# A change to a kernel

A Trainium2 kernel in Tile for eight cores. Each change is traced through the code before it is run; then its result is given, and at the end why.

## The inputs

From the reference program:

~~~python
kernel_name = 'mk_xattn_seq_d1_seqx_r2_13e2b8'
_drawn_inputs = setup_float32
def setup_float32(seed: int=0):
    np.random.seed(seed)
    _w = jnp.asarray
    def _rec_inputs():
        import jax
        import jax.numpy as jnp
        _rk = jax.random.key(0)
        x = -0.0002928 + 1 * jax.random.normal(jax.random.fold_in(_rk, 1), (8, 1024, 512), jnp.float32)
        _lenS = 1024 - jax.random.randint(jax.random.fold_in(_rk, 7), (8,), 0, max(1, 1024 // 4) + 1, jnp.int32)
        _lenS2 = 64 - jax.random.randint(jax.random.fold_in(_rk, 8), (8,), 0, max(1, 64 // 4) + 1, jnp.int32)
        _ctx_1024P = jax.random.normal(jax.random.fold_in(_rk, 11), (8, 16, 512), jnp.float32)
        _ctx_1024c = jax.random.dirichlet(jax.random.fold_in(_rk, 511), 0.3 * jnp.ones((16,), jnp.float32), (8, 64))
        _ctx_1024t = jnp.einsum('bsk,bkd->bsd', _ctx_1024c, _ctx_1024P)
        _ctx_1024t = _ctx_1024t * jax.lax.rsqrt(jnp.mean(jnp.square(_ctx_1024t)) + 1e-12) * 0.953939
        ctx_1024 = -1.39393e-06 + 0.999914 * (_ctx_1024t + 0.3 * jax.random.normal(jax.random.fold_in(_rk, 611), (8, 64, 512), jnp.float32))
        return (x, ctx_1024)
    x, ctx_1024 = _rec_inputs()
    def _L0_xattn_setup():
        import jax, jax.numpy as jnp
        import numpy as np
        D_MODEL = 512
        NUM_HEADS = 16
        D_K = D_MODEL // NUM_HEADS
        LN_EPS = 1e-05
        key = jax.random.key(0)
        ks = jax.random.split(key, 9)
        B, S = (2, 1024)
        scale = 1.0 / np.sqrt(D_MODEL)
        return {'query': jax.random.normal(ks[0], (B, S, D_MODEL), jnp.float32), 'key': jax.random.normal(ks[1], (B, S, D_MODEL), jnp.float32), 'value': jax.random.normal(ks[2], (B, S, D_MODEL), jnp.float32), 'w_q': jax.random.normal(ks[3], (D_MODEL, D_MODEL), jnp.float32) * scale, 'w_k': jax.random.normal(ks[4], (D_MODEL, D_MODEL), jnp.float32) * scale, 'w_v': jax.random.normal(ks[5], (D_MODEL, D_MODEL), jnp.float32) * scale, 'w_o': jax.random.normal(ks[6], (D_MODEL, D_MODEL), jnp.float32) * scale, 'b_o': jnp.zeros((D_MODEL,), jnp.float32), 'ln_gamma': jnp.ones((D_MODEL,), jnp.float32), 'ln_beta': jnp.zeros((D_MODEL,), jnp.float32)}
    _L0_xattn_all = _L0_xattn_setup()
    _L0_xattn_in = {k: v for k, v in _L0_xattn_all.items() if k in ('w_q', 'w_k', 'w_v', 'w_o', 'b_o', 'ln_gamma', 'ln_beta')}
    del _L0_xattn_all
    return {'x': x, 'ctx_1024': ctx_1024, 'L0_xattn_w_q': _L0_xattn_in['w_q'], 'L0_xattn_w_k': _L0_xattn_in['w_k'], 'L0_xattn_w_v': _L0_xattn_in['w_v'], 'L0_xattn_w_o': _L0_xattn_in['w_o'], 'L0_xattn_b_o': _L0_xattn_in['b_o'], 'L0_xattn_ln_gamma': _L0_xattn_in['ln_gamma'], 'L0_xattn_ln_beta': _L0_xattn_in['ln_beta']}
def setup_float32(seed=0):
    import zlib
    import numpy as np
    out = dict(_drawn_inputs(seed))
    spreads = {'L0_xattn_b_o': (0.0, 0.1),
     'L0_xattn_ln_gamma': (1.0, 0.2),
     'L0_xattn_ln_beta': (0.0, 0.1)}
    factors = {}
    for name, (base, spread) in spreads.items():
        noise = np.random.default_rng([zlib.crc32(name.encode()), seed]).standard_normal(out[name].shape)
        drawn = base * np.exp(spread * noise) if base else spread * noise
        out[name] = jnp.asarray(drawn.astype(out[name].dtype))
    for name, factor in factors.items():
        out[name] = (out[name] * factor).astype(out[name].dtype)
    return out
def setup_inputs():
    return {k: jnp.asarray(v).astype(jnp.bfloat16) for k, v in setup_float32(0).items()}
~~~

## The kernel

This version passes the check below.

~~~python
from concourse import mybir, bass
from concourse.libnrt import PhysicalAddress, get_dma_mask_from_physical, logical_to_physical_core_id
from concourse.kernels.custom_comms.mesh import tile_mesh_allgather_device
from concourse.masks import make_identity
BF = mybir.dt.bfloat16
F32 = mybir.dt.float32
ALU = mybir.AluOpType
ACTF = mybir.ActivationFunctionType
ET = mybir.EngineType
NT = 8
EARLY = (1, 4, 5)
ORDER = (1, 4, 5, 2, 3, 6, 7)
SCALE = 1.0 / (32.0 ** 0.5)
WARM = 5
WARM2 = 2
FW = 16
RC_LO, RC_HI = 1e-20, 1e20
ALL_OK = 8 * 128 * NT * 16
def input_shard_spec():
    c = ("core_a", "core_b", "hbm")
    return {"x": (c, None, None), "ctx_1024": (c, None, None)}
def kernel(tc, ins, outs):
    nc = tc.nc
    x, ctx_in, out = ins["x"], ins["ctx_1024"], outs[0]
    wq, wk, wv, wo = (ins["L0_xattn_w_" + k] for k in "qkvo")
    b_o, gam, bet = ins["L0_xattn_b_o"], ins["L0_xattn_ln_gamma"], ins["L0_xattn_ln_beta"]
    outv = out.rearrange("b (j p) d -> p b j d", p=128)
    mm = nc.tensor.matmul
    PS = bass.MemoryType.PSUM
    with (
        tc.sbuf_pool(name="const", bufs=1) as cp,
        tc.sbuf_pool(name="work", bufs=3) as wp,
        tc.tile_pool(name="tp", bufs=2, space=PS) as tpp,
        tc.tile_pool(name="mmp", bufs=2, space=PS) as mmp,
        tc.tile_pool(name="scp", bufs=2, space=PS) as scp,
        tc.tile_pool(name="avp", bufs=1, space=PS) as avp,
    ):
        cnat = cp.tile([64, 512], BF, name="cnat")
        wT = {k: cp.tile([128, 4, 512], BF, name="wT" + k) for k in "qkvo"}
        xTr = cp.tile([128, 4, 768], BF, name="xTr")
        xt = [cp.tile([128, 2, 512], BF, name=f"x{i}") for i in range(4)]
        xv = x[0].rearrange("(j p) d -> p j d", p=128)
        bb = cp.tile([128, 512], BF, name="bb")
        gb = cp.tile([128, 512], BF, name="gb")
        be = cp.tile([128, 512], BF, name="be")
        def xload(s):
            nc.scalar.dma_start(out=xt[s][:], in_=xv[:, 2 * s:2 * s + 2, :])
        xload(0)
        for k, w in (("q", wq), ("k", wk), ("v", wv), ("o", wo)):
            nc.sync.dma_start_transpose(out=wT[k][:], in_=w[:])
        nc.sync.dma_start_transpose(out=xTr[:], in_=x[0, 256:1024, :])
        nc.scalar.dma_start(out=cnat[:], in_=ctx_in[0])
        nc.scalar.dma_start(out=bb[:], in_=b_o[:].partition_broadcast(128))
        nc.scalar.dma_start(out=gb[:], in_=gam[:].partition_broadcast(128))
        nc.scalar.dma_start(out=be[:], in_=bet[:].partition_broadcast(128))
        for i in range(1, 4):
            xload(i)
        ident = cp.tile([128, 128], BF, name="ident")
        make_identity(nc, ident[:])
        nc.scalar.preload_act_table_set("natural_log_exp_and_others")
        warm = cp.tile([128, 512], BF, name="warm")
        nc.vector.memset(warm[:], 0.0)
        epst = cp.tile([128, 1], F32, name="epst")
        nc.vector.memset(epst[:], 1e-5)
        def warmup(n):
            wps = mmp.tile([128, 512], F32, tag="mm", name="wps")
            for _ in range(n):
                mm(wps[:], lhsT=warm[:, 0:128], rhs=warm[:], start=True, stop=True)
        KB = cp.tile([128, 4, 2, 2, 64], BF, name="KB")
        nc.vector.memset(KB[:], 0.0)
        VB = cp.tile([128, 8, 66], BF, name="VB")
        nc.vector.memset(VB[:], 0.0)
        nc.vector.memset(VB[0:64, :, 32:33], 1.0)
        nc.vector.memset(VB[64:128, :, 65:66], 1.0)
        cT = cp.tile([128, 4, 2, 64], BF, name="cT")
        x01 = [cp.tile([128, 4, 128], BF, name=f"xT{i}") for i in range(2)]
        xT = [t[:] for t in x01] + [xTr[:, :, i * 128:(i + 1) * 128] for i in range(6)]
        QT = [cp.tile([128, 4, 128], BF, name=f"QT{i}") for i in range(NT)]
        EE = [cp.tile([128, 8, 128], BF, name=f"E{i}") for i in range(NT)]
        cxT = [cp.tile([128, 4, 128], BF, name=f"cxT{i}") for i in range(NT)]
        DR = cp.tile([128, NT, 16], F32, name="DR")
        xb = [cp.tile([128, 512], F32, name=f"xb{j}") for j in range(NT)]
        ob = [cp.tile([128, 512], BF, name=f"ob{i}") for i in range(NT)]
        every = [cp.tile([128, 7, 512], BF, name=f"ev{i}") for i in range(NT)]
        ones = cp.tile([128, 1], BF, name="ones")
        nc.vector.memset(ones[:], 1.0)
        fmine = cp.tile([1, FW], F32, name="fmine")
        nc.vector.memset(fmine[:], 0.0)
        fall = cp.tile([1, 8, FW], F32, name="fall")
        fsum = cp.tile([1, 1], F32, name="fsum")
        fint = cp.tile([1, 1], mybir.dt.int32, name="fint")
        vcopy, acopy = nc.vector.tensor_copy, nc.scalar.copy
        def do_c():
            t = tpp.tile([128, 4, 64], BF, tag="tp", name="tpc")
            for c in range(4):
                nc.tensor.transpose(t[:, c, :], cnat[:, c * 128:(c + 1) * 128], ident[0:64, 0:64])
            vcopy(cT[:, :, 0, :], t[:])
            acopy(cT[:, :, 1, :], t[:])
        def do_K():
            kp = mmp.tile([128, 4, 64], F32, tag="mm", name="kp")
            for m in range(4):
                for c in range(4):
                    mm(kp[:, m, :], lhsT=wT["k"][:, c, m * 128:(m + 1) * 128], rhs=cT[:, c, 0, :], start=(c == 0), stop=(c == 3))
            for g in range(4):
                (vcopy if g % 2 else acopy)(KB[32 * g:32 * g + 32, :, g // 2, g % 2, :], kp[32 * g:32 * g + 32, :, :])
        def do_V():
            vp = mmp.tile([128, 8, 2, 32], F32, tag="mm", name="vp")
            for c in range(4):
                mm(vp[:], lhsT=cT[:, c, :, :], rhs=wT["v"][:, c, :], start=(c == 0), stop=(c == 3))
            vcopy(VB[0:64, :, 0:32], vp[0:64, :, 0, :])
            acopy(VB[64:128, :, 33:65], vp[64:128, :, 1, :])
        def do_A(j, eng):
            t = tpp.tile([128, 4, 128], BF, tag="tp", name="tpx")
            for c in range(4):
                nc.tensor.transpose(t[:, c, :], xt[j // 2][:, j % 2, c * 128:(c + 1) * 128], ident[:])
            eng(x01[j][:], t[:])
        def do_B(j, eng):
            p = mmp.tile([128, 4, 128], F32, tag="mm", name="qp")
            for m in range(4):
                for c in range(4):
                    mm(p[:, m, :], lhsT=wT["q"][:, c, m * 128:(m + 1) * 128], rhs=xT[j][:, c, :], start=(c == 0), stop=(c == 3))
            eng(QT[j][:], p[:])
        def do_C(j):
            for h in range(2):
                p = scp.tile([128, 4, 128], F32, tag="sc", name="sp")
                for k in range(4):
                    mm(p[:, k, :], lhsT=KB[:, 2 * h + k // 2, k % 2, :, :], rhs=QT[j][:, 2 * h + k // 2, :], start=True, stop=True)
                nc.scalar.activation(EE[j][:, 4 * h:4 * h + 4, :], p[:], ACTF.Exp, scale=SCALE)
        cxs, tpe, ops, ys, mvs, rss, zs = {}, {}, {}, {}, {}, {}, {}
        def do_D(j):
            cx = cxs[j] = wp.tile([128, 2, 8, 32], BF, name="cx")
            a = avp.tile([128, 2, 512], F32, tag="av", name="av")
            for t in range(8):
                mm(a[:, t // 4, (t % 4) * 66:(t % 4 + 1) * 66], lhsT=EE[j][:, t, :], rhs=VB[:, t, :], start=True, stop=True)
            av = a[:, :, 0:264].rearrange("p b (h d) -> p b h d", d=33)
            r = DR[:, j].rearrange("p (b h) -> p b h", b=2)
            nc.vector.reciprocal(r, av[:, :, :, 32])
            nc.vector.tensor_tensor(cx[:], av[:, :, :, 0:32], r.unsqueeze(3).to_broadcast([128, 2, 8, 32]), op=ALU.mult)
        def do_E(j, eng):
            t = tpe[j] = tpp.tile([128, 4, 128], BF, tag="tp", name="tpcx")
            cxf = cxs[j].rearrange("p b h d -> p (b h d)")
            for m in range(4):
                nc.tensor.transpose(t[:, m, :], cxf[:, m * 128:(m + 1) * 128], ident[:])
            eng(cxT[j][:], t[:])
        def do_F(j, half=None):
            if half in (0, None):
                ops[j] = mmp.tile([128, 512], F32, tag="mm", name="op")
            for m in range(4) if half is None else (0, 1) if half == 0 else (2, 3):
                mm(ops[j][:], lhsT=cxT[j][:, m, :], rhs=wT["o"][:, m, :], start=(m == 0), stop=(m == 3))
        def do_Y(j):
            y = ys[j] = wp.tile([128, 512], F32, name="y")
            nc.vector.tensor_tensor(y[:], ops[j][:], xb[j][:], op=ALU.add)
        def do_S(j):
            do_S1(j)
            do_S2(j)
        def do_S1(j):
            st = wp.tile([128, 6], F32, name="st")
            nc.vector.bn_stats(st[:], ys[j][:])
            mv = mvs[j] = wp.tile([128, 2], F32, name="mv")
            nc.vector.bn_aggr(mv[:], st[:])
        def do_S2(j):
            mv = mvs[j]
            rs = rss[j] = wp.tile([128, 1], F32, name="rs")
            nc.scalar.activation(rs[:], mv[:, 1:2], ACTF.Ln, bias=epst[:])
            nc.scalar.activation(rs[:], rs[:], ACTF.Exp, scale=-0.5)
        def do_Z1(j):
            z = zs[j] = wp.tile([128, 512], BF, name="z")
            nc.vector.tensor_scalar(z[:], ys[j][:], mvs[j][:, 0:1], rss[j][:], op0=ALU.subtract, op1=ALU.mult)
        def do_Z2(j, ge=None, ae=None, send=True):
            z = zs[j]
            (ge or nc.vector).tensor_tensor(z[:], z[:], gb[:], op=ALU.mult)
            (ae or nc.vector).tensor_tensor(ob[j][:], z[:], be[:], op=ALU.add)
            if send:
                do_send(j)
        def do_xb(j):
            nc.gpsimd.tensor_tensor(xb[j][:], xt[j // 2][:, j % 2, :], bb[:], op=ALU.add)
        do_xb(0)
        do_xb(1)
        for k, t in enumerate([wT[w][0:1, 3, 511:512] for w in "qkvo"] + [xTr[0:1, 3, 767:768]]):
            nc.gpsimd.tensor_copy(fall[:, k, 0:1], t)
        cc_cm = tc.collective(replica_groups=[list(range(8))], shared_outs=[e[:] for e in every] + [fall[:]], sems=2 * NT + 1)
        cc = cc_cm.__enter__()
        def do_send(i):
            src = ob[i][:]
            for arm in tc.SwitchCoreId([ET.Pool, ET.SP], n=256):
                r = arm.logical % 8
                lg0 = (arm.logical - r) % 128
                me = arm.pa.phys
                if r != 0:
                    tp_ = logical_to_physical_core_id(lg0, arm.node_id_4, trn_type="TRN2")
                    pa = PhysicalAddress.from_phys(tp_, arm.node_id_4)
                    mask = get_dma_mask_from_physical(me, tp_)
                    g = 0 if r in EARLY else 1
                    dst = every[i][:, ORDER.index(r)]
                    cc.remote_dma(dst, src, remote_sem=cc.sems[2 * i + g], pid=pa.pnc, routing_id=pa.rid, dma_engine_mask=mask)
                else:
                    if i == 0:
                        cc.wait_entry_barrier(synchronizes=[e[:] for e in every])
                    tot = [0, 0]
                    for q in range(1, 8):
                        sp = logical_to_physical_core_id(lg0 + q, arm.node_id_4, trn_type="TRN2")
                        tot[0 if q in EARLY else 1] += bin(get_dma_mask_from_physical(sp, me)).count("1")
                    ev = every[i]
                    nc.sync.dma_start(out=outv[:, 0, i, :], in_=src)
                    cc.wait_inc(cc.sems[2 * i], tot[0], acquire=[ev[:, 0:3]])
                    nc.sync.dma_start(out=outv[:, 1, i, :], in_=ev[:, 0])
                    nc.sync.dma_start(out=outv[:, 4:6, i, :], in_=ev[:, 1:3])
                    cc.wait_inc(cc.sems[2 * i + 1], tot[1], acquire=[ev[:, 3:7]])
                    for k in range(2):
                        nc.sync.dma_start(out=outv[:, 2 + 4 * k:4 + 4 * k, i, :], in_=ev[:, 3 + 2 * k:5 + 2 * k])
        finc = []
        def do_flag():
            drf = DR.rearrange("p j h -> p (j h)")
            ok = cp.tile([128, NT * 16], F32, name="ok")
            okc = cp.tile([128, 1], F32, name="okc")
            okb = cp.tile([128, 1], BF, name="okb")
            nc.vector.tensor_scalar(ok[:], drf, RC_HI, None, op0=ALU.is_lt)
            nc.vector.scalar_tensor_tensor(ok[:], drf, RC_LO, ok[:], op0=ALU.is_gt, op1=ALU.mult, accum_out=okc[:])
            vcopy(okb[:], okc[:])
            fp = tpp.tile([1, 1], F32, tag="tp", name="fp")
            mm(fp[:], lhsT=okb[:], rhs=ones[:], start=True, stop=True)
            vcopy(fmine[:, 0:1], fp[:])
            finc.append(cc.remote_dma_broadcast_einops(fall[:], fmine[:], remote_sem=cc.sems[2 * NT], repeat="R p f -> S p R f"))
        def do_safe():
            mine = nc.dram_tensor("safe_mine", [1024, 512], BF)
            full = nc.dram_tensor("safe_full", [8, 1024, 512], BF)
            for j in range(NT):
                for h in range(2):
                    p = scp.tile([128, 8, 64], F32, tag="sc", name="sps")
                    for m in range(2):
                        mm(p[:, 4 * m:4 * m + 4, :], lhsT=QT[j][:, 2 * h + m, :], rhs=KB[:, 2 * h + m, :, :, :], start=True, stop=True)
                    mx = wp.tile([128, 8], F32, name="mx")
                    nc.vector.tensor_reduce(mx[:], p[:], axis=mybir.AxisListType.X, op=ALU.max)
                    e = wp.tile([128, 8, 64], F32, name="y")
                    nc.vector.tensor_tensor(e[:], p[:], mx.unsqueeze(2).to_broadcast([128, 8, 64]), op=ALU.subtract)
                    eb = wp.tile([128, 512], BF, name="cx")
                    nc.scalar.activation(eb[:], e.rearrange("p h k -> p (h k)"), ACTF.Exp, scale=SCALE)
                    t = tpp.tile([128, 4, 128], BF, tag="tp", name="tpe")
                    for k in range(4):
                        nc.tensor.transpose(t[:, k, :], eb[:, k * 128:(k + 1) * 128], ident[:])
                    vcopy(EE[j][:, 4 * h:4 * h + 4, :], t[:])
                do_D(j)
                do_E(j, vcopy)
                do_F(j)
                do_Y(j)
                do_S(j)
                do_Z1(j)
                do_Z2(j, send=False)
                nc.sync.dma_start(out=mine[j * 128:(j + 1) * 128, :], in_=ob[j][:])
            tile_mesh_allgather_device(tc, full[:], mine[:], replica_groups=[list(range(8))])
            nc.sync.dma_start(out=out[:], in_=full[:])
        gp = nc.gpsimd
        with tc.manual_schedule(engines={ET.PE, ET.Activation, ET.DVE}):
            warmup(WARM)
            do_A(0, vcopy)
            do_A(1, acopy)
            do_c()
            warmup(WARM2)
            do_B(0, vcopy)
            do_B(1, acopy)
            do_K()
            do_C(0)
            do_V()
            do_C(1)
            do_xb(2)
            do_D(0)
            do_D(1)
            do_E(0, acopy)
            do_F(0)
            do_Y(0)
            do_S(0)
            do_E(1, acopy)
            do_B(2, acopy)
            do_F(1)
            do_Z1(0)
            do_Z2(0)
            do_Y(1)
            do_S(1)
            do_C(2)
            do_B(3, acopy)
            pend = [1]
            for j in range(2, NT):
                if j + 1 < NT:
                    do_xb(j + 1)
                do_D(j)
                for i in pend:
                    do_Z1(i)
                    do_Z2(i, gp, gp)
                pend = []
                if j + 1 < NT:
                    do_C(j + 1)
                if j == NT - 1:
                    do_F(j - 1, 0)
                elif j > 2:
                    do_F(j - 1)
                    do_Y(j - 1)
                    do_S1(j - 1)
                if j + 2 < NT:
                    do_B(j + 2, acopy)
                do_E(j, acopy)
                if 2 < j < NT - 1:
                    do_S2(j - 1)
                    pend = [j - 1]
            do_F(6, 1)
            do_F(7)
            do_Y(6)
            do_S(6)
            do_Y(7)
            do_S1(7)
            do_Z1(6)
            do_Z2(6)
            do_S2(7)
            do_flag()
            do_Z1(7)
            do_Z2(7)
        cc.wait_inc(cc.sems[2 * NT], finc[0], acquire=[fall[:]])
        cc_cm.__exit__(None, None, None)
        nc.vector.tensor_reduce(fsum[:], fall[:, :, 0:1].rearrange("p r f -> p (r f)"), axis=mybir.AxisListType.X, op=ALU.add)
        nc.vector.tensor_copy(fint[:], fsum[:])
        total = nc.values_load(fint[0:1, 0:1], min_val=0, max_val=ALL_OK)
        with tc.If(total != ALL_OK, preferred_fallthrough_block=False):
            do_safe()
~~~

## The check

Each version is built for the chip and then run in the instruction-level simulator with its race detector on. The run must end, and the outputs must be finite and agree with the reference within bounds. A version can fail by a data race, a semaphore race, a deadlock, NaN or inf, wrong values, a read of memory that it has not written, or a refusal by the build. The simulator fills memory that was never written with NaN and refuses most reads of bytes that still belong to an earlier tile. Tile gives a tile its slot at its first write; tiles of one tag take their slots in the order in which the code first writes them, while other ready work may be reordered; a deadlock over slots is found when the kernel is built. The race detector takes semaphore waits and drains, with what follows from them, as order. Queue order serves between TensorE's matmuls and transposes, except in the row-tile case below; on another engine it does not order a compute instruction's write after an earlier compute instruction's read, whatever the distance. It also counts as data races, when nothing orders them, two engines on one PSUM bank and 32-partition quadrant, reads included; two matmuls from different row tiles of one tiling mode into one bank and quadrant; and two Pool instructions in which different Q7 cores both read or both write the same 16 partitions, the cores being counted from each operand's start partition. A wait on an engine's compute instruction covers its earlier compute instructions. Most reads of SBUF or PSUM bytes last written under another tensor's name are refused, padding included.

## Change 1, to the kernel above

~~~diff
--- before.py
+++ after.py
@@ -44,19 +44,20 @@
         gb = cp.tile([128, 512], BF, name="gb")
         be = cp.tile([128, 512], BF, name="be")
         def xload(s):
-            nc.scalar.dma_start(out=xt[s][:], in_=xv[:, 2 * s:2 * s + 2, :])
-        xload(0)
+            nc.sync.dma_start(out=xt[s][:], in_=xv[:, 2 * s:2 * s + 2, :])
+        nc.sync.dma_start(out=xt[0][:, 0], in_=xv[:, 0])
+        nc.scalar.dma_start(out=cnat[:], in_=ctx_in[0])
         for k, w in (("q", wq), ("k", wk), ("v", wv), ("o", wo)):
             nc.sync.dma_start_transpose(out=wT[k][:], in_=w[:])
+        nc.scalar.dma_start(out=xt[0][:, 1], in_=xv[:, 1])
         nc.sync.dma_start_transpose(out=xTr[:], in_=x[0, 256:1024, :])
-        nc.scalar.dma_start(out=cnat[:], in_=ctx_in[0])
-        nc.scalar.dma_start(out=bb[:], in_=b_o[:].partition_broadcast(128))
-        nc.scalar.dma_start(out=gb[:], in_=gam[:].partition_broadcast(128))
-        nc.scalar.dma_start(out=be[:], in_=bet[:].partition_broadcast(128))
         for i in range(1, 4):
             xload(i)
         ident = cp.tile([128, 128], BF, name="ident")
         make_identity(nc, ident[:])
+        vrow = cp.tile([1, 3, 512], BF, name="vrow")
+        for i, v in enumerate((b_o, gam, bet)):
+            nc.gpsimd.dma_start(out=vrow[:, i], in_=v[:].unsqueeze(0))
         nc.scalar.preload_act_table_set("natural_log_exp_and_others")
         warm = cp.tile([128, 512], BF, name="warm")
         nc.vector.memset(warm[:], 0.0)
@@ -66,12 +67,13 @@
             wps = mmp.tile([128, 512], F32, tag="mm", name="wps")
             for _ in range(n):
                 mm(wps[:], lhsT=warm[:, 0:128], rhs=warm[:], start=True, stop=True)
-        KB = cp.tile([128, 4, 2, 2, 64], BF, name="KB")
-        nc.vector.memset(KB[:], 0.0)
-        VB = cp.tile([128, 8, 66], BF, name="VB")
-        nc.vector.memset(VB[:], 0.0)
-        nc.vector.memset(VB[0:64, :, 32:33], 1.0)
-        nc.vector.memset(VB[64:128, :, 65:66], 1.0)
+        KB = [cp.tile([128, 4, 2, 64], BF, name=f"KB{i}") for i in range(2)]
+        VB = [cp.tile([128, 4, 66], BF, name=f"VB{i}") for i in range(2)]
+        for i in range(2):
+            nc.vector.memset(KB[i][:], 0.0)
+            nc.vector.memset(VB[i][:], 0.0)
+            nc.vector.memset(VB[i][0:64, :, 32:33], 1.0)
+            nc.vector.memset(VB[i][64:128, :, 65:66], 1.0)
         cT = cp.tile([128, 4, 2, 64], BF, name="cT")
         x01 = [cp.tile([128, 4, 128], BF, name=f"xT{i}") for i in range(2)]
         xT = [t[:] for t in x01] + [xTr[:, :, i * 128:(i + 1) * 128] for i in range(6)]
@@ -84,6 +86,8 @@
         every = [cp.tile([128, 7, 512], BF, name=f"ev{i}") for i in range(NT)]
         ones = cp.tile([128, 1], BF, name="ones")
         nc.vector.memset(ones[:], 1.0)
+        orow = cp.tile([1, 128], BF, name="orow")
+        nc.vector.memset(orow[:], 1.0)
         fmine = cp.tile([1, FW], F32, name="fmine")
         nc.vector.memset(fmine[:], 0.0)
         fall = cp.tile([1, 8, FW], F32, name="fall")
@@ -102,13 +106,19 @@
                 for c in range(4):
                     mm(kp[:, m, :], lhsT=wT["k"][:, c, m * 128:(m + 1) * 128], rhs=cT[:, c, 0, :], start=(c == 0), stop=(c == 3))
             for g in range(4):
-                (vcopy if g % 2 else acopy)(KB[32 * g:32 * g + 32, :, g // 2, g % 2, :], kp[32 * g:32 * g + 32, :, :])
+                (acopy if g // 2 else vcopy)(KB[g // 2][32 * g:32 * g + 32, :, g % 2, :], kp[32 * g:32 * g + 32, :, :])
         def do_V():
             vp = mmp.tile([128, 8, 2, 32], F32, tag="mm", name="vp")
             for c in range(4):
                 mm(vp[:], lhsT=cT[:, c, :, :], rhs=wT["v"][:, c, :], start=(c == 0), stop=(c == 3))
-            vcopy(VB[0:64, :, 0:32], vp[0:64, :, 0, :])
-            acopy(VB[64:128, :, 33:65], vp[64:128, :, 1, :])
+            for i, eng in enumerate((vcopy, acopy)):
+                eng(VB[i][0:64, :, 0:32], vp[0:64, 4 * i:4 * i + 4, 0, :])
+                eng(VB[i][64:128, :, 33:65], vp[64:128, 4 * i:4 * i + 4, 1, :])
+        def do_rows():
+            for i, (t, eng) in enumerate(((bb, vcopy), (gb, acopy), (be, acopy))):
+                rp = scp.tile([128, 512], F32, tag="sc", name="rp")
+                mm(rp[:], lhsT=orow[:], rhs=vrow[:, i], start=True, stop=True)
+                eng(t[:], rp[:])
         def do_A(j, eng):
             t = tpp.tile([128, 4, 128], BF, tag="tp", name="tpx")
             for c in range(4):
@@ -124,14 +134,14 @@
             for h in range(2):
                 p = scp.tile([128, 4, 128], F32, tag="sc", name="sp")
                 for k in range(4):
-                    mm(p[:, k, :], lhsT=KB[:, 2 * h + k // 2, k % 2, :, :], rhs=QT[j][:, 2 * h + k // 2, :], start=True, stop=True)
+                    mm(p[:, k, :], lhsT=KB[k % 2][:, 2 * h + k // 2, :, :], rhs=QT[j][:, 2 * h + k // 2, :], start=True, stop=True)
                 nc.scalar.activation(EE[j][:, 4 * h:4 * h + 4, :], p[:], ACTF.Exp, scale=SCALE)
         cxs, tpe, ops, ys, mvs, rss, zs = {}, {}, {}, {}, {}, {}, {}
         def do_D(j):
             cx = cxs[j] = wp.tile([128, 2, 8, 32], BF, name="cx")
             a = avp.tile([128, 2, 512], F32, tag="av", name="av")
             for t in range(8):
-                mm(a[:, t // 4, (t % 4) * 66:(t % 4 + 1) * 66], lhsT=EE[j][:, t, :], rhs=VB[:, t, :], start=True, stop=True)
+                mm(a[:, t // 4, (t % 4) * 66:(t % 4 + 1) * 66], lhsT=EE[j][:, t, :], rhs=VB[t // 4][:, t % 4, :], start=True, stop=True)
             av = a[:, :, 0:264].rearrange("p b (h d) -> p b h d", d=33)
             r = DR[:, j].rearrange("p (b h) -> p b h", b=2)
             nc.vector.reciprocal(r, av[:, :, :, 32])
@@ -174,8 +184,6 @@
                 do_send(j)
         def do_xb(j):
             nc.gpsimd.tensor_tensor(xb[j][:], xt[j // 2][:, j % 2, :], bb[:], op=ALU.add)
-        do_xb(0)
-        do_xb(1)
         for k, t in enumerate([wT[w][0:1, 3, 511:512] for w in "qkvo"] + [xTr[0:1, 3, 767:768]]):
             nc.gpsimd.tensor_copy(fall[:, k, 0:1], t)
         cc_cm = tc.collective(replica_groups=[list(range(8))], shared_outs=[e[:] for e in every] + [fall[:]], sems=2 * NT + 1)
@@ -228,7 +236,8 @@
                 for h in range(2):
                     p = scp.tile([128, 8, 64], F32, tag="sc", name="sps")
                     for m in range(2):
-                        mm(p[:, 4 * m:4 * m + 4, :], lhsT=QT[j][:, 2 * h + m, :], rhs=KB[:, 2 * h + m, :, :, :], start=True, stop=True)
+                        for i in range(2):
+                            mm(p[:, 4 * m + 2 * i:4 * m + 2 * i + 2, :], lhsT=QT[j][:, 2 * h + m, :], rhs=KB[i][:, 2 * h + m, :, :], start=True, stop=True)
                     mx = wp.tile([128, 8], F32, name="mx")
                     nc.vector.tensor_reduce(mx[:], p[:], axis=mybir.AxisListType.X, op=ALU.max)
                     e = wp.tile([128, 8, 64], F32, name="y")
@@ -253,30 +262,35 @@
         with tc.manual_schedule(engines={ET.PE, ET.Activation, ET.DVE}):
             warmup(WARM)
             do_A(0, vcopy)
-            do_A(1, acopy)
             do_c()
             warmup(WARM2)
+            do_rows()
+            do_xb(0)
+            do_xb(1)
             do_B(0, vcopy)
+            do_A(1, acopy)
             do_B(1, acopy)
             do_K()
             do_C(0)
+            do_C(1)
             do_V()
-            do_C(1)
             do_xb(2)
             do_D(0)
             do_D(1)
             do_E(0, acopy)
+            do_E(1, acopy)
             do_F(0)
             do_Y(0)
-            do_S(0)
-            do_E(1, acopy)
+            do_S1(0)
             do_B(2, acopy)
+            do_S2(0)
             do_F(1)
             do_Z1(0)
             do_Z2(0)
             do_Y(1)
-            do_S(1)
+            do_S1(1)
             do_C(2)
+            do_S2(1)
             do_B(3, acopy)
             pend = [1]
             for j in range(2, NT):
@@ -289,14 +303,14 @@
                 pend = []
                 if j + 1 < NT:
                     do_C(j + 1)
+                if j + 2 < NT:
+                    do_B(j + 2, acopy)
                 if j == NT - 1:
                     do_F(j - 1, 0)
                 elif j > 2:
                     do_F(j - 1)
                     do_Y(j - 1)
                     do_S1(j - 1)
-                if j + 2 < NT:
-                    do_B(j + 2, acopy)
                 do_E(j, acopy)
                 if 2 < j < NT - 1:
                     do_S2(j - 1)
~~~

### Trace

**Step 1. The hunks in order.**
- Loads: `xload` moves to the SP queue. `xt[0]` is loaded as two halves, `[:, 0]` on SP and `[:, 1]` on Activation. `cnat` is issued earlier. The three `partition_broadcast` loads go away and `vrow` [1,3,512] is loaded by Pool DMAs.
- `KB` becomes two tiles [128,4,2,64] and `VB` two tiles [128,4,66], with memsets per tile. `orow` [1,128] is new.
- `do_K` and `do_V` get new targets and a new engine split.
- `do_rows` is new: three `rp` tiles of tag "sc" and copies into `bb`, `gb`, `be`.
- `do_C`, `do_D` and `do_safe` index the split tiles.
- `do_xb(0)` and `do_xb(1)` move from before the collective into the schedule.
- Prologue: `do_A(1)`, `do_C(1)`, `do_E(1)` and the `S1`/`S2` calls move. In the loop `do_B(j + 2)` goes before `do_F(j - 1)`.

**Step 2. Loads.** Is every byte of `xt` still written? `xt[0][:, 0]` takes `xv[:, 0]`, both [128,512], and `xt[0][:, 1]` takes `xv[:, 1]`; `for i in range(1, 4): xload(i)` fills the rest. `cnat` is loaded once. Plain copies now share the SP queue with the five transposes. The Trainium skill's DMA page says a transpose next to ordinary DMAs needs nothing, and that only two transposing streams corrupt each other. All five transposes remain on SP, one stream.

**Step 3. `vrow`.** `vrow[:, i]` is [1,512] and `v[:].unsqueeze(0)` is [1,512], bf16 to bf16, so no cast. i = 0, 1, 2 cover the tile. Only partition 0 exists and only `do_rows` reads it. Tile tracks the DMA write against the matmul read.

**Step 4. `do_rows` as an operation.** `mm(rp[:], lhsT=orow[:], rhs=vrow[:, i], start=True, stop=True)` contracts over K=1: [1,128] transposed times [1,512] gives [128,512] fp32, 2 KiB, one bank. `orow` is memset to 1.0 before the schedule. Each product is 1.0 times a bf16 value, so the copy back to bf16 is exact, and `bb`, `gb`, `be` hold what the broadcast loads held. Row tiles: K=1 starts at partition 0 in all three matmuls, so no second row tile of that mode writes the bank.

**Step 5. Do three `rp` tiles in two "sc" slots block?** i=0 takes slot 0, i=1 slot 1, and i=2 needs the `vcopy` of `bb`. DVE order before it is the `do_A(0)` copy and the `do_c` copy, both fed by earlier PE work. ACT order is the `do_c` copy, `gb`, `be`, then the `do_A(1)` copy. `do_C(0)` then takes the slots after the `gb` and `be` copies. No copy waits on a later PE instruction, so the chain drains.

**Step 6. `KB` layout.** Old: g went to `[m, g//2, g%2]`, read with index `k % 2`. New: g goes to `KB[g // 2][.., m, g % 2]`, read as `KB[k % 2][:, 2 * h + k // 2]`. For h=1, k=3: chunk 3, tile 1, columns g=2 and g=3, heads 14 and 15, as before. Unwritten blocks are zero from the memsets. In `do_K`, DVE reads quadrants 0 and 1 of `kp` and ACT reads 2 and 3, which are disjoint.

**Step 7. `VB` and a bank question.** t = 4h+k is read as `VB[t // 4][:, t % 4]`; `vp[.., 4 * i:4 * i + 4, ..]` fills it: t=0 is tile 0 slot 0, t=5 is tile 1 slot 1, t=7 is tile 1 slot 3. The ones columns 32 and 65 are not covered by columns 0:32 and 33:65. But DVE reads `vp[0:64, 0:4, 0]` and ACT reads `vp[0:64, 4:8, 0]`: one bank, the same quadrants, two engines. The PSUM page of the Trainium skill counts read against read as a collision. Does anything order them? Both reads are of one tile, and Tile serializes any same-bank pair of two engines within a tensor, so ACT waits for DVE's two copies. Those copies need only the `vp` matmuls, so the wait does not close a cycle.

**Step 8. `do_safe`.** For m=1, i=1, columns 6:8 of `p` receive `KB[1][:, 2 * h + 1]`, 2×64 columns. The old order was g = 2i+b, the same. Each matmul has `start=True`, but nothing accumulates, so clearing the bits costs nothing; data is not cleared.

**Step 9. The moved `do_xb`.** `bb` is now written in `do_rows`, which the code traces before `do_xb(0)` and `do_xb(1)`. Had they stayed in place, they would read `bb` before any write; they did not. `do_xb(2)` onward comes later still. `do_Y(0)` reads `xb[0]` after that. The `fall` copies that read the ends of the five transposed tiles remain before `cc_cm.__enter__()`, so the hold between transposes and remote traffic is not among the removed lines.

**Step 10. Prologue slots.** "tp": `tpx`(0), `tpc`, `tpx`(1), E(0), E(1); each has a copy that depends on earlier work. `do_B(0)` needs `x01[0]` only; `do_A(1)` precedes `do_B(1)`. "mm": B0, B1, K, V, F0, B2, F1, B3. K needs B0's vcopy, V B1's acopy, F0 K's copies, B2 V's copies, F1 `do_Y(0)`. On DVE `do_Y(0)` follows D(0) and D(1), which precede F0 on PE. ACT runs E0, E1, the B2 copy, then `do_S2(0)`; Z1(0) on DVE waits for that, and Y(1) follows. B2 on PE precedes F1 and waits on nothing behind Z1(0). `C(1)` before `V`: its exps precede V's acopies on ACT, and C(1) needs only `KB` and `QT[1]`.

**Step 11. Does swapping B and F deadlock the loop?** j=3: PE runs D3, C4, B5, F2, E3. B5 takes B3's slot, F2 takes B4's after the acopy of iteration 2. F2 reads `cxT[2]`, from E(2) of iteration 2. j=4: B6 takes B5's slot, F3 takes F2's after Y(2), which DVE runs before D4. j=5: B7, then F4 after Y(3). j=6: no B, F5. j=7: `do_F(6, 0)` as before. ACT order B copy, E copy, `S2` matches PE order B, F, E. Z1 of `pend` reads `rss` set in the previous trip; for j=2 `do_S2(1)` has been called.

**Step 12. Space.** SBUF grows by about 3 KiB for `vrow` and 256 bytes for `orow`; `every` at 56 KiB and the rest leave the total near 170 KiB, far from the roughly 208 usable. PSUM is still 2+2+2+2 banks.

**Step 13. Weighing.** The riskiest new access is the shared read of `vp` by DVE and ACT, closed by Tile's ordering of two engines on one bank within a tensor. Next is `bb` read by Pool, closed by `do_rows()` standing before `do_xb(0)`. No ordering, layout or slot fault was found; the forecast is that this version passes.

Verdict before the run: it passes the check (chance of passing: 88 in 100).

### Result

The version passed the check.

## Why change 1 passed

A near version read memory that it had not written, or went out of bounds:

~~~text
concourse.bass_interp.WorkerFailure: Worker process crashed during simulation: 1 (exit code 1), 2 (exit code 1), 3 (exit code 1), 4 (exit code 1), 5 (exit code 1), 6 (exit code 1), 7 (exit code 1), 8 (exit code 1)
Worker 1 raised RuntimeError: Attempt to read data for sbuf tensor bb_122 (id: 16) accessed memory that's uninitialized
(The other workers' errors are in this exception's `raised`, and on stderr.)
~~~

From that version to this one:

~~~diff
--- before.py
+++ after.py
@@ -185,6 +185,4 @@
         def do_xb(j):
             nc.gpsimd.tensor_tensor(xb[j][:], xt[j // 2][:, j % 2, :], bb[:], op=ALU.add)
-        do_xb(0)
-        do_xb(1)
         for k, t in enumerate([wT[w][0:1, 3, 511:512] for w in "qkvo"] + [xTr[0:1, 3, 767:768]]):
             nc.gpsimd.tensor_copy(fall[:, k, 0:1], t)
@@ -268,4 +266,6 @@
             warmup(WARM2)
             do_rows()
+            do_xb(0)
+            do_xb(1)
             do_B(0, vcopy)
             do_A(1, acopy)
~~~

The version passes because each tile that changed hands is written before it is read. The weak point is `bb`. The base kernel filled it by a `partition_broadcast` DMA before `do_xb(0)`. Now `vcopy` in `do_rows()` writes it, inside the manual schedule, while `xb[j]` is computed on Pool, which that schedule does not list.

`do_xb(0)` and `do_xb(1)` stand directly after `do_rows()`. Tile derives read-after-write from the traced access history, so Pool waits for the copy into `bb`. `do_Y(0)` then waits for `xb[0]`.

The near version kept both calls before `cc_cm = tc.collective(...)`, ahead of any write of `bb`. With no earlier writer in trace order, the later copy can only follow the read. Its message says so: "sbuf tensor bb_122 (id: 16) accessed memory that's uninitialized". The reader is likely `do_xb(0)`; the message names only the tensor. The rule that decides is the check's: a version can fail by a read of memory that it has not written.

The other risky spot is `vp`, read by DVE and ACT in the same bank and quadrants. Tile's serializing of same-bank pairs within a tensor orders them, and the simulator run reported no conflict.

On a chip. No chip run of this version is shown, and a pass in the simulator leaves that open.

The trace in hindsight. The forecast was right. Step 9 decided it: it saw that `do_xb(0)` and `do_xb(1)` left in place "would read `bb` before any write", which is the near version's message. Step 13 ranked `vp` above `bb`; the near run shows `bb` failing when the two calls stay before the collective.

Step 10 is incomplete: its list '"mm": B0, B1, K, V, F0, B2, F1, B3' has eight tiles, but both `warmup` calls first write a `wps` of that tag, so there are ten. The two leave the slot parity unchanged and have no reader, so its waits stand.

Recounted and holding: the loop slots of step 11, the columns of steps 6 to 8, and the total near 170 KiB. The pass settles, for the simulator, the `vp` doubt of step 7 and the slot doubts of steps 5, 10 and 11.

To carry over. When a tile's producer moves from an early DMA to a computed copy later in the code, find every reader, including those on engines outside the manual schedule, and check that each is traced after the new write.
